# A change to a kernel

A Trainium2 kernel in Tile for eight cores. Each change is traced through the code before it is run; then its result is given, and at the end why.

## The inputs

From the reference program:

~~~python
kernel_name = 'mk_adj_resnorm_d2_adj_r2_7364a3'
~~~

The reference program's inputs, by name, type and shape, before any split over the cores:

~~~text
x: bfloat16 [16, 512, 512]
adj: bfloat16 [16, 512, 512]
L0_gnn_Wq: bfloat16 [512, 512]
L0_gnn_Wk: bfloat16 [512, 512]
L0_gnn_Wv: bfloat16 [512, 512]
L0_gnn_Wo: bfloat16 [512, 512]
L1_gnn_router_w: bfloat16 [512, 4]
L1_gnn_router_b: bfloat16 [4]
L1_gnn_expert_w: bfloat16 [4, 512, 512]
L1_gnn_bn_gamma: bfloat16 [4, 512]
L1_gnn_bn_beta: bfloat16 [4, 512]
~~~

## The kernel

This version passes the check below.

~~~python
import concourse.bass as bass
import concourse.replica_groups as rg
from concourse import mybir
from concourse.libnrt import PhysicalAddress
from concourse.masks import make_identity
AF = mybir.ActivationFunctionType
ALU = mybir.AluOpType
AX = mybir.AxisListType
F32 = mybir.dt.float32
BF = mybir.dt.bfloat16
I32 = mybir.dt.int32
ENG = mybir.EngineType
NB = 2
D = 512
C = 4
H = 16
SCALE = 512 ** -0.5
EPS = 1e-5
ALL = ("core_a", "core_b", "hbm")
def input_shard_spec():
    return {"x": (ALL, None, None), "adj": (ALL, None, None)}
def _phys(logical):
    return PhysicalAddress.from_phys(rg.logical_to_physical_core_id(logical, 0))
def _mask(a, b):
    return rg.get_dma_mask_from_physical(a.phys, b.phys)
def kernel(tc, ins, outs):
    nc = tc.nc
    out = outs[0]
    x, adj = ins["x"], ins["adj"]
    PS = bass.MemoryType.PSUM
    from contextlib import ExitStack
    with ExitStack() as st:
        const = st.enter_context(tc.tile_pool(name="const", bufs=1))
        big = st.enter_context(tc.tile_pool(name="big", bufs=1))
        work = st.enter_context(tc.tile_pool(name="work", bufs=6))
        small = st.enter_context(tc.tile_pool(name="small", bufs=8))
        psS = st.enter_context(tc.tile_pool(name="psS", bufs=3, space=PS))
        psO = st.enter_context(tc.tile_pool(name="psO", bufs=1, space=PS))
        psM = st.enter_context(tc.tile_pool(name="psM", bufs=1, space=PS))
        nc.scalar.preload_act_table_set("natural_log_exp_and_others")
        def nat(ap):
            return ap.rearrange("(c p) d -> p c d", p=128)
        xn = [big.tile([128, C, D], BF, name=f"xn{b}") for b in range(NB)]
        an = [big.tile([128, C, D], BF, name=f"an{b}", tag=f"an{b}") for b in range(NB)]
        wn = {k: big.tile([128, C, D], BF, name=f"wn_{k}", tag=f"wn_{k}") for k in "qkvo"}
        Wd = {k: nat(ins["L0_gnn_W" + k][:, :]) for k in "qkvo"}
        nc.sync.dma_start(out=xn[0][:], in_=nat(x[0]))
        for k in "qk":
            nc.sync.dma_start(out=wn[k][:], in_=Wd[k])
        nc.sync.dma_start(out=an[0][:], in_=nat(adj[0]))
        nc.sync.dma_start(out=wn["v"][:], in_=Wd["v"])
        nc.sync.dma_start(out=xn[1][:], in_=nat(x[1]))
        nc.sync.dma_start(out=an[1][:], in_=nat(adj[1]))
        nc.sync.dma_start(out=wn["o"][:], in_=Wd["o"])
        rw = const.tile([128, C, 4], BF, name="rw")
        rb = const.tile([128, 4], BF, name="rb")
        gb = const.tile([8, D], BF, name="gb")
        nc.gpsimd.dma_start(out=rw[:], in_=ins["L1_gnn_router_w"].rearrange("(c p) e -> p c e", p=128))
        nc.gpsimd.dma_start(
            out=rb[:], in_=ins["L1_gnn_router_b"].rearrange("(o e) -> o e", o=1).broadcast_to([128, 4]))
        nc.gpsimd.dma_start(out=gb[0:4, :], in_=ins["L1_gnn_bn_gamma"][:, :])
        nc.gpsimd.dma_start(out=gb[4:8, :], in_=ins["L1_gnn_bn_beta"][:, :])
        ident = const.tile([128, 128], BF, name="ident")
        make_identity(nc, ident[:])
        ones = const.tile([128, 32], BF, name="ones")
        nc.vector.memset(ones[:], 1.0)
        iota = const.tile([128, 4], F32, name="iota")
        for e in range(4):
            nc.vector.memset(iota[:, e:e + 1], float(e))
        WT = {k: const.tile([128, C, D], BF, name=f"WT_{k}") for k in "qkvo"}
        gbT = const.tile([128, C, 8], F32, name="gbT")
        xT = [big.tile([128, C, D], BF, name=f"xT{b}", tag=f"xT{b}") for b in range(NB)]
        aT = [big.tile([128, C, D], BF, name=f"aT{b}") for b in range(NB)]
        E = [big.tile([128, C, D], BF, name=f"E{b}") for b in range(NB)]
        QT = [big.tile([128, C, D], BF, name=f"QT{b}", tag=f"QT{b}") for b in range(NB)]
        KT = [big.tile([128, C, D], BF, name=f"KT{b}", tag=f"KT{b}") for b in range(NB)]
        V = [big.tile([128, C, D], BF, name=f"V{b}", tag=f"V{b}") for b in range(NB)]
        oT = [big.tile([128, C, D], BF, name=f"oT{b}") for b in range(NB)]
        x1 = [big.tile([128, C, D], BF, name=f"x1_{b}", tag=f"V{b}") for b in range(NB)]
        YT = [big.tile([128, C, D], BF, name=f"YT{b}", tag=f"xT{b}") for b in range(NB)]
        gT = [big.tile([128, C, D], BF, name=f"gT{b}", tag=f"an{b}") for b in range(NB)]
        We = [big.tile([128, C, D], BF, name=f"We{b}", tag="wn_" + "qk"[b]) for b in range(NB)]
        NST = 32
        stat = const.tile([128, NST], F32, name="stat")
        nc.vector.memset(stat[:], 0.0)
        oneh = [const.tile([128, 4], F32, name=f"oneh{b}") for b in range(NB)]
        eps = const.tile([128, 1], F32, name="eps")
        nc.vector.memset(eps[:], EPS)
        ones_f = const.tile([128, 128], F32, name="ones_f")
        nc.vector.memset(ones_f[:], 1.0)
        mode = ["S"]
        rot = [0]
        def bank(shape, dt, name):
            rot[0] += 1
            if mode[0] == "S" and rot[0] % 4:
                return psS.tile(shape, dt, name=name, tag="S")
            return psM.tile(shape, dt, name=name, tag="mm")
        def copy(eng, out, in_):
            if eng == "a":
                nc.scalar.copy(out=out, in_=in_)
            else:
                nc.vector.tensor_copy(out=out, in_=in_)
        def t_x(b, kc, eng="v"):
            tp = bank([128, D], BF, "tp")
            for c in range(C):
                nc.tensor.transpose(tp[:, c * 128:(c + 1) * 128], xn[b][:, c, kc * 128:(kc + 1) * 128], ident[:])
            copy(eng, xT[b][:, kc, :], tp[:])
        def t_adj(b, kc):
            tp = bank([128, D], BF, "tp")
            for c in range(C):
                nc.tensor.transpose(tp[:, c * 128:(c + 1) * 128], an[b][:, c, kc * 128:(kc + 1) * 128], ident[:])
            nc.scalar.activation(E[b][:, kc, :], tp[:], AF.Exp, scale=2.0)
            nc.vector.tensor_copy(out=aT[b][:, kc, :], in_=tp[:])
        def t_w(k, c, eng="v"):
            tp = bank([128, C, 128], BF, "tp")
            for kc in range(C):
                nc.tensor.transpose(tp[:, kc, :], wn[k][:, c, kc * 128:(kc + 1) * 128], ident[:])
            copy(eng, WT[k][:, :, c * 128:(c + 1) * 128], tp[:])
        def p_T(dst, w, b, g, eng="v"):
            ps = bank([128, D], F32, "pj")
            for kc in range(C):
                nc.tensor.matmul(ps[:], WT[w][:, kc, g * 128:(g + 1) * 128], xT[b][:, kc, :],
                                 start=kc == 0, stop=kc == C - 1)
            copy(eng, dst[:, g, :], ps[:])
        def p_V(b, mc):
            ps = bank([128, D], F32, "pj")
            for kc in range(C):
                nc.tensor.matmul(ps[:], xT[b][:, kc, mc * 128:(mc + 1) * 128], WT["v"][:, kc, :],
                                 start=kc == 0, stop=kc == C - 1)
            copy("v", V[b][:, mc, :], ps[:])
        cnt = [0]
        S_of, P_of = {}, {}
        def emit_S(u):
            b, g, mc = u
            S_of[u] = [psS.tile([128, 2, D], F32, name="S", tag="S") for _ in range(2)]
            for j in range(4):
                nc.tensor.matmul(S_of[u][j // 2][:, j % 2, :], KT[b][32 * j:32 * j + 32, g, mc * 128:(mc + 1) * 128],
                                 QT[b][32 * j:32 * j + 32, g, :], start=True, stop=True, tile_position=(32 * j, 0))
        def emit_exp(u):
            b, g, mc = u
            P = work.tile([128, C, D], BF, name="P", bufs=7)
            P_of[u] = P
            for hf in range(2):
                es = work.tile([128, 2, D], BF, name="es", bufs=3)
                nc.scalar.activation(es[:], S_of[u][hf][:], AF.Exp, scale=SCALE)
                ebc = E[b][:, mc, :].rearrange("p (o n) -> p o n", o=1).broadcast_to([128, 2, D])
                cnt[0] += 1
                eng = nc.gpsimd if cnt[0] % 3 == 0 else nc.vector
                eng.tensor_tensor(out=P[:, 2 * hf:2 * hf + 2, :], in0=es[:], in1=ebc, op=ALU.mult)
            del S_of[u]
        NH = D // 2
        def emit_PV(b, g, nh):
            os_ps = psO.tile([128, 2, NH], F32, name="os_ps")
            n0 = nh * NH
            for mc in range(C):
                for j in range(4):
                    h = 4 * g + j
                    nc.tensor.matmul(os_ps[32 * j:32 * j + 32, 0, :], V[b][:, mc, h * 32:(h + 1) * 32],
                                     P_of[(b, g, mc)][:, j, n0:n0 + NH],
                                     start=mc == 0, stop=False, tile_position=(0, 32 * j), skip_group_check=True)
                for j in range(4):
                    nc.tensor.matmul(os_ps[32 * j:32 * j + 32, 1, :], ones[:], P_of[(b, g, mc)][:, j, n0:n0 + NH],
                                     start=False, stop=mc == C - 1, tile_position=(0, 32 * j), skip_group_check=True)
            ln = work.tile([128, NH], F32, name="ln", bufs=2)
            nc.scalar.activation(ln[:], os_ps[:, 1, :], AF.Ln)
            nc.scalar.activation(ln[:], ln[:], AF.Exp, scale=-1.0)
            nc.vector.tensor_tensor(out=oT[b][:, g, n0:n0 + NH], in0=os_ps[:, 0, :], in1=ln[:], op=ALU.mult)
        def ln_from(ps, dst, eng="v"):
            s6 = small.tile([128, 6], F32, name="s6")
            nc.vector.bn_stats(out=s6[:], in_=ps[:])
            mv = small.tile([128, 2], F32, name="mv")
            nc.vector.bn_aggr(out=mv[:], in_=s6[:])
            r = small.tile([128, 2], F32, name="rs")
            nc.scalar.activation(r[:, 0:1], mv[:, 1:2], AF.Ln, bias=eps[:])
            nc.scalar.activation(r[:, 0:1], r[:, 0:1], AF.Exp, scale=-0.5)
            nc.vector.scalar_tensor_tensor(out=r[:, 1:2], in0=mv[:, 0:1], scalar=-1.0, in1=r[:, 0:1],
                                           op0=ALU.mult, op1=ALU.mult)
            if eng == "a":
                nc.scalar.activation(dst, ps[:], AF.Identity, scale=r[:, 0:1], bias=r[:, 1:2])
            else:
                nc.vector.tensor_scalar(out=dst, in0=ps[:], scalar1=r[:, 0:1], scalar2=r[:, 1:2],
                                        op0=ALU.mult, op1=ALU.add)
        def oproj(b, c):
            ps = bank([128, D], F32, "z")
            nc.tensor.matmul(ps[:], ident[:], xn[b][:, c, :], start=True, stop=False)
            for g in range(C):
                nc.tensor.matmul(ps[:], oT[b][:, g, c * 128:(c + 1) * 128], WT["o"][:, g, :],
                                 start=False, stop=g == C - 1)
            ln_from(ps, x1[b][:, c, :])
        def router(b):
            xm_ps = bank([128, C], F32, "xm_ps")
            for kc in range(C):
                for c in range(C):
                    nc.tensor.matmul(xm_ps[:, kc:kc + 1], x1[b][:, c, kc * 128:(kc + 1) * 128], ones[:, 0:1],
                                     start=c == 0, stop=c == C - 1)
            xm = small.tile([128, C], F32, name="xm")
            nc.vector.tensor_scalar(out=xm[:], in0=xm_ps[:], scalar1=1.0 / 512, scalar2=None, op0=ALU.mult)
            xr = small.tile([128, C, 4], F32, name="xr", bufs=2)
            nc.vector.tensor_tensor(out=xr[:], in0=rw[:],
                                    in1=xm[:].rearrange("p (c o) -> p c o", o=1).broadcast_to([128, C, 4]),
                                    op=ALU.mult)
            xs = small.tile([128, 4], F32, name="xs")
            nc.vector.tensor_reduce(out=xs[:], in_=xr[:].rearrange("p c e -> p e c"), axis=AX.X, op=ALU.add)
            return xs
        def router2(b, xs):
            sc_ps = bank([128, 4], F32, "sc_ps")
            nc.tensor.matmul(sc_ps[:], ones_f[:], xs[:], start=True, stop=True)
            sc = small.tile([128, 4], F32, name="sc")
            nc.vector.tensor_tensor(out=sc[:], in0=sc_ps[:], in1=rb[:], op=ALU.add)
            mx = small.tile([128, 1], F32, name="mx")
            nc.vector.tensor_reduce(out=mx[:], in_=sc[:], axis=AX.X, op=ALU.max)
            lt = small.tile([128, 4], F32, name="lt")
            nc.vector.tensor_scalar(out=lt[:], in0=sc[:], scalar1=mx[:], scalar2=100.0, op0=ALU.is_lt, op1=ALU.mult)
            nc.vector.tensor_tensor(out=lt[:], in0=lt[:], in1=iota[:], op=ALU.add)
            idx = stat[:, 16 + b:17 + b]
            nc.vector.tensor_reduce(out=idx, in_=lt[:], axis=AX.X, op=ALU.min)
            nc.vector.tensor_scalar(out=oneh[b][:], in0=iota[:], scalar1=idx, scalar2=None, op0=ALU.is_equal)
            ii = small.tile([1, 1], I32, name="ii")
            nc.vector.tensor_copy(out=ii[:], in_=stat[0:1, 16 + b:17 + b])
            rv = nc.sync.value_load(ii[0:1, 0:1], min_val=0, max_val=3)
            src = ins["L1_gnn_expert_w"].rearrange("e (c p) k -> p e c k", p=128)
            nc.sync.dma_start(out=We[b][:], in_=src[:, bass.ds(rv, 1), :, :].rearrange("p o c k -> p (o c) k"))
        def y_mm(b, kc):
            ps = bank([128, D], F32, "y")
            for c in range(C):
                nc.tensor.matmul(ps[:], x1[b][:, c, kc * 128:(kc + 1) * 128], aT[b][:, c, :],
                                 start=c == 0, stop=c == C - 1)
            nc.scalar.copy(out=YT[b][:, kc, :], in_=ps[:])
        def yw(b, k):
            ps = bank([128, D], F32, "yw")
            for dc in range(C):
                nc.tensor.matmul(ps[:], We[b][:, dc, k * 128:(k + 1) * 128], YT[b][:, dc, :],
                                 start=dc == 0, stop=dc == C - 1)
            s6 = small.tile([128, 6], F32, name="s6")
            nc.vector.bn_stats(out=s6[:], in_=ps[:])
            mv = small.tile([128, 2], F32, name="mv")
            nc.vector.bn_aggr(out=mv[:], in_=s6[:])
            o = b * 8 + k
            nc.vector.tensor_copy(out=stat[:, o:o + 1], in_=mv[:, 0:1])
            nc.vector.scalar_tensor_tensor(out=stat[:, o + 4:o + 5], in0=mv[:, 0:1], scalar=mv[:, 0:1],
                                           in1=mv[:, 1:2], op0=ALU.mult, op1=ALU.add)
            nc.scalar.copy(out=gT[b][:, k, :], in_=ps[:])
        def t_gb():
            tpg = bank([128, C, 8], BF, "tpg")
            for kc in range(C):
                nc.tensor.transpose(tpg[:, kc, :], gb[:, kc * 128:(kc + 1) * 128], ident[0:8, 0:8])
            nc.vector.tensor_copy(out=gbT[:], in_=tpg[:])
        jobs = []
        def job(key, cost, fn, *a):
            jobs.append((key, cost, fn, a))
        def QK(b, g, w=True):
            for k, dst in (("q", QT), ("k", KT)):
                if w:
                    job(("qk", b, g), 0.27, t_w, k, g)
            for k, dst in (("q", QT), ("k", KT)):
                job(("qk", b, g), 1.06, p_T, dst[b], k, b, g)
        for kc in range(C):
            job(("E", 0), 0.27, t_adj, 0, kc)
        for c in range(C):
            job(("V", 0), 0.27, t_w, "v", c)
        for mc in range(C):
            job(("V", 0), 1.06, p_V, 0, mc)
        for g in range(1, C):
            QK(0, g)
        for kc in range(C):
            job(("xT", 1), 0.27, t_x, 1, kc)
        QK(1, 0, False)
        for kc in range(C):
            job(("E", 1), 0.27, t_adj, 1, kc)
        for mc in range(C):
            job(("V", 1), 1.06, p_V, 1, mc)
        for g in range(1, C):
            QK(1, g, False)
        for c in range(C):
            job(("wo",), 0.27, t_w, "o", c)
        job(("gb",), 0.1, t_gb)
        for c in range(C):
            job(("o", 0), 1.3, oproj, 0, c)
        xs_of = {}
        def r1(b):
            xs_of[b] = router(b)
        def r2(b):
            router2(b, xs_of[b])
        job(("r", 0), 0.6, r1, 0)
        job(("y", 0), 1.06, y_mm, 0, 0)
        job(("r", 0), 0.1, r2, 0)
        for kc in range(1, C):
            job(("y", 0), 1.06, y_mm, 0, kc)
        for k in range(C):
            job(("yw", 0), 1.06, yw, 0, k)
        def pour(budget=None, upto=None):
            while jobs:
                if upto is not None:
                    if not any(k == upto for k, *_ in jobs):
                        return budget
                elif budget <= 0:
                    return budget
                _, cost, fn, a = jobs.pop(0)
                fn(*a)
                if budget is not None:
                    budget -= cost
            return budget
        units = [(b, g, mc) for b in range(NB) for g in range(C) for mc in range(C)]
        with tc.manual_schedule(engines={ENG.PE}):
            for kc in range(C):
                t_x(0, kc, "av"[kc % 2])
            for k in "qk":
                t_w(k, 0, "a" if k == "q" else "v")
            p_T(QT[0], "q", 0, 0, "a")
            p_T(KT[0], "k", 0, 0, "v")
            pour(upto=("E", 0))
            mode[0] = "M"
            emit_S(units[0])
            emit_exp(units[0])
            pv = []
            credit = 0.0
            for i, u in enumerate(units):
                b, g, mc = u
                if i + 1 < len(units):
                    nb, ng, nmc = units[i + 1]
                    pour(upto=("qk", nb, ng))
                    pour(upto=("E", nb))
                    emit_S(units[i + 1])
                    emit_exp(units[i + 1])
                if i + 3 < len(units):
                    pour(upto=("qk",) + units[i + 3][:2])
                if b == 0 or g < C - 1 or mc < C - 1:
                    credit = pour(min(credit, 0) + 0.95)
                if pv:
                    pour(upto=("V", pv[0][0]))
                    emit_PV(*pv.pop(0))
                if mc == C - 1:
                    pv += [(b, g, 0), (b, g, 1)]
            mode[0] = "S"
            while pv:
                emit_PV(*pv.pop(0))
                credit = pour(1.0)
            b = 1
            for c in range(C):
                oproj(b, c)
                pour(1.0)
            pour(upto=("yw", 0))
            xs = router(b)
            y_mm(b, 0)
            router2(b, xs)
            for kc in range(1, C):
                y_mm(b, kc)
            for k in range(C):
                yw(b, k)
        groups = [list(range(8))]
        every = const.tile([128, 8, NST], F32, name="every")
        with tc.collective(replica_groups=groups, shared_outs=[every[:]], sems=1) as cc:
            inc = cc.remote_dma_broadcast_einops(every[:], stat[:], remote_sem=cc.sems[0],
                                                 repeat="R p f -> S p R f")
            cc.wait_inc(cc.sems[0], inc, acquire=[every[:]])
        ab = [small.tile([128, 2, C], F32, name=f"ab{b}") for b in range(NB)]
        for b in range(NB):
            ga = small.tile([128, C, 4], F32, name="ga")
            gsel = small.tile([128, 2, C], F32, name="gsel")
            ohb = oneh[b][:].rearrange("p (o e) -> p o e", o=1).broadcast_to([128, C, 4])
            for t in range(2):
                nc.vector.tensor_tensor(out=ga[:], in0=gbT[:, :, 4 * t:4 * t + 4], in1=ohb, op=ALU.mult)
                nc.vector.tensor_reduce(out=gsel[:, t, :], in_=ga[:], axis=AX.X, op=ALU.add)
            w = small.tile([128, 8, 2], F32, name="w")
            nc.vector.tensor_scalar(out=w[:], in0=every[:, :, 16:18], scalar1=stat[:, 16 + b:17 + b], scalar2=None,
                                    op0=ALU.is_equal)
            wc = small.tile([128, 1], F32, name="wc")
            nc.vector.tensor_reduce(out=wc[:], in_=w[:], axis=AX.XY, op=ALU.add)
            nc.vector.tensor_scalar(out=wc[:], in0=wc[:], scalar1=1.0, scalar2=None, op0=ALU.max)
            nc.vector.reciprocal(out=wc[:], in_=wc[:])
            pr = small.tile([128, 8, 2, 8], F32, name="pr", bufs=1)
            nc.vector.tensor_tensor(
                out=pr[:], in0=every[:, :, 0:16].rearrange("p r (b k) -> p r b k", b=2),
                in1=w[:].rearrange("p r (b o) -> p r b o", o=1).broadcast_to([128, 8, 2, 8]), op=ALU.mult)
            sm = small.tile([128, 8], F32, name="sm")
            nc.vector.tensor_reduce(out=sm[:], in_=pr[:].rearrange("p r b k -> p k (r b)"), axis=AX.X, op=ALU.add)
            nc.vector.tensor_scalar(out=sm[:], in0=sm[:], scalar1=wc[:], scalar2=None, op0=ALU.mult)
            va = small.tile([128, C], F32, name="va")
            nc.vector.tensor_tensor(out=va[:], in0=sm[:, 0:4], in1=sm[:, 0:4], op=ALU.mult)
            nc.vector.tensor_tensor(out=va[:], in0=sm[:, 4:8], in1=va[:], op=ALU.subtract)
            nc.scalar.activation(va[:], va[:], AF.Ln, bias=eps[:])
            nc.scalar.activation(va[:], va[:], AF.Exp, scale=-0.5)
            nc.vector.tensor_tensor(out=ab[b][:, 0, :], in0=va[:], in1=gsel[:, 0, :], op=ALU.mult)
            nc.vector.tensor_tensor(out=va[:], in0=sm[:, 0:4], in1=ab[b][:, 0, :], op=ALU.mult)
            nc.vector.tensor_tensor(out=ab[b][:, 1, :], in0=gsel[:, 1, :], in1=va[:], op=ALU.subtract)
        NCH = 8
        fint = [big.tile([128, C, D], BF, name=f"fin{b}", tag=f"KT{b}") for b in range(NB)]
        fin = [fint[i // C][:, i % C, :] for i in range(NCH)]
        recv = [big.tile([128, 7, D], BF, name=f"recv{i}") for i in range(NCH)]
        for b in range(NB):
            yT = big.tile([128, C, D], BF, name="yT", tag=f"QT{b}")
            for k in range(C):
                nc.scalar.activation(yT[:, k, :], gT[b][:, k, :], AF.Relu,
                                     scale=ab[b][:, 0, k:k + 1], bias=ab[b][:, 1, k:k + 1])
            for c in range(C):
                ps = bank([128, D], F32, "z2")
                for k in range(C):
                    nc.tensor.matmul(ps[:, k * 128:(k + 1) * 128], yT[:, k, c * 128:(c + 1) * 128], ident[:],
                                     start=k == 0, stop=False)
                nc.tensor.matmul(ps[:], ident[:], x1[b][:, c, :], start=False, stop=True)
                ln_from(ps, fin[b * C + c])
        def orow(rank, i):
            b, c = divmod(i, C)
            return out[2 * rank + b, c * 128:(c + 1) * 128, :]
        with tc.collective(replica_groups=groups, shared_outs=[r[:] for r in recv], sems=NCH) as cc:
            for arm in tc.SwitchCoreId([ENG.Pool, ENG.SP, ENG.Activation], n=128):
                r = arm.logical % 8
                root = arm.logical - r
                dst = _phys(root)
                if r == 0:
                    cc.wait_entry_barrier(synchronizes=[])
                    for i in range(NCH):
                        nc.sync.dma_start(out=orow(0, i), in_=fin[i])
                    n_inc = sum(_mask(_phys(root + s), dst).bit_count() for s in range(1, 8))
                    for i in range(NCH):
                        cc.wait_inc(cc.sems[i], n_inc, acquire=[recv[i][:]])
                        for s in range(1, 8):
                            (nc.sync if s % 2 else nc.scalar).dma_start(out=orow(s, i), in_=recv[i][:, s - 1, :])
                else:
                    for i in range(NCH):
                        cc.remote_dma(recv[i][:, r - 1, :], fin[i], remote_sem=cc.sems[i], pid=dst.pnc,
                                      routing_id=dst.rid, dma_engine_mask=_mask(arm.pa, dst))
~~~

## The check

Each version is built for the chip and then run in the instruction-level simulator with its race detector on. The run must end, and the outputs must be finite and agree with the reference within bounds. A version can fail by a data race, a semaphore race, a deadlock, NaN or inf, wrong values, a read of memory that it has not written, or a refusal by the build. The simulator fills memory that was never written with NaN and refuses most reads of bytes that still belong to an earlier tile. Tile gives a tile its slot at its first write; tiles of one tag take their slots in the order in which the code first writes them, while other ready work may be reordered; a deadlock over slots is found when the kernel is built.

## Change 1, to the kernel above

~~~diff
--- before.py
+++ after.py
@@ -35,8 +35,7 @@
         work = st.enter_context(tc.tile_pool(name="work", bufs=6))
         small = st.enter_context(tc.tile_pool(name="small", bufs=8))
         psS = st.enter_context(tc.tile_pool(name="psS", bufs=3, space=PS))
-        psO = st.enter_context(tc.tile_pool(name="psO", bufs=1, space=PS))
-        psM = st.enter_context(tc.tile_pool(name="psM", bufs=1, space=PS))
+        psM = st.enter_context(tc.tile_pool(name="psM", bufs=2, space=PS))
         nc.scalar.preload_act_table_set("natural_log_exp_and_others")
         def nat(ap):
             return ap.rearrange("(c p) d -> p c d", p=128)
@@ -71,12 +70,16 @@
         gbT = const.tile([128, C, 8], F32, name="gbT")
         xT = [big.tile([128, C, D], BF, name=f"xT{b}", tag=f"xT{b}") for b in range(NB)]
         aT = [big.tile([128, C, D], BF, name=f"aT{b}") for b in range(NB)]
-        E = [big.tile([128, C, D], BF, name=f"E{b}") for b in range(NB)]
+        E = [big.tile([128, C, D], BF, name=f"E{b}", tag=f"E{b}") for b in range(NB)]
         QT = [big.tile([128, C, D], BF, name=f"QT{b}", tag=f"QT{b}") for b in range(NB)]
         KT = [big.tile([128, C, D], BF, name=f"KT{b}", tag=f"KT{b}") for b in range(NB)]
-        V = [big.tile([128, C, D], BF, name=f"V{b}", tag=f"V{b}") for b in range(NB)]
+        V = [big.tile([128, C, H, 33], BF, name=f"V{b}") for b in range(NB)]
+        on = [big.tile([128, C, D], BF, name=f"on{b}", tag="wn_" + "vo"[b]) for b in range(NB)]
+        rall = [const.tile([128, C, C, 4], F32, name=f"rall{b}") for b in range(NB)]
+        for b in range(NB):
+            nc.gpsimd.memset(V[b][:, :, :, 32:33], 1.0)
         oT = [big.tile([128, C, D], BF, name=f"oT{b}") for b in range(NB)]
-        x1 = [big.tile([128, C, D], BF, name=f"x1_{b}", tag=f"V{b}") for b in range(NB)]
+        x1 = [big.tile([128, C, D], BF, name=f"x1_{b}", tag=f"QT{b}") for b in range(NB)]
         YT = [big.tile([128, C, D], BF, name=f"YT{b}", tag=f"xT{b}") for b in range(NB)]
         gT = [big.tile([128, C, D], BF, name=f"gT{b}", tag=f"an{b}") for b in range(NB)]
         We = [big.tile([128, C, D], BF, name=f"We{b}", tag="wn_" + "qk"[b]) for b in range(NB)]
@@ -109,8 +112,8 @@
             tp = bank([128, D], BF, "tp")
             for c in range(C):
                 nc.tensor.transpose(tp[:, c * 128:(c + 1) * 128], an[b][:, c, kc * 128:(kc + 1) * 128], ident[:])
-            nc.scalar.activation(E[b][:, kc, :], tp[:], AF.Exp, scale=2.0)
             nc.vector.tensor_copy(out=aT[b][:, kc, :], in_=tp[:])
+            nc.scalar.activation(E[b][:, kc, :], aT[b][:, kc, :], AF.Exp, scale=2.0)
         def t_w(k, c, eng="v"):
             tp = bank([128, C, 128], BF, "tp")
             for kc in range(C):
@@ -127,7 +130,7 @@
             for kc in range(C):
                 nc.tensor.matmul(ps[:], xT[b][:, kc, mc * 128:(mc + 1) * 128], WT["v"][:, kc, :],
                                  start=kc == 0, stop=kc == C - 1)
-            copy("v", V[b][:, mc, :], ps[:])
+            copy("v", V[b][:, mc, :, 0:32], ps[:].rearrange("p (h d) -> p h d", d=32))
         cnt = [0]
         S_of, P_of = {}, {}
         def emit_S(u):
@@ -138,33 +141,35 @@
                                  QT[b][32 * j:32 * j + 32, g, :], start=True, stop=True, tile_position=(32 * j, 0))
         def emit_exp(u):
             b, g, mc = u
-            P = work.tile([128, C, D], BF, name="P", bufs=7)
+            P = work.tile([128, C, D], BF, name="P", bufs=6)
             P_of[u] = P
             for hf in range(2):
                 es = work.tile([128, 2, D], BF, name="es", bufs=3)
                 nc.scalar.activation(es[:], S_of[u][hf][:], AF.Exp, scale=SCALE)
                 ebc = E[b][:, mc, :].rearrange("p (o n) -> p o n", o=1).broadcast_to([128, 2, D])
                 cnt[0] += 1
-                eng = nc.gpsimd if cnt[0] % 3 == 0 else nc.vector
+                eng = nc.gpsimd if cnt[0] % 8 in (2, 5, 7) else nc.vector
                 eng.tensor_tensor(out=P[:, 2 * hf:2 * hf + 2, :], in0=es[:], in1=ebc, op=ALU.mult)
             del S_of[u]
-        NH = D // 2
-        def emit_PV(b, g, nh):
-            os_ps = psO.tile([128, 2, NH], F32, name="os_ps")
-            n0 = nh * NH
-            for mc in range(C):
+        def emit_PV(b, g, np_):
+            os_ps = psM.tile([128, 2, 4, 33], F32, name="os_ps", tag="mm")
+            for i in range(2):
                 for j in range(4):
-                    h = 4 * g + j
-                    nc.tensor.matmul(os_ps[32 * j:32 * j + 32, 0, :], V[b][:, mc, h * 32:(h + 1) * 32],
-                                     P_of[(b, g, mc)][:, j, n0:n0 + NH],
-                                     start=mc == 0, stop=False, tile_position=(0, 32 * j), skip_group_check=True)
-                for j in range(4):
-                    nc.tensor.matmul(os_ps[32 * j:32 * j + 32, 1, :], ones[:], P_of[(b, g, mc)][:, j, n0:n0 + NH],
-                                     start=False, stop=mc == C - 1, tile_position=(0, 32 * j), skip_group_check=True)
-            ln = work.tile([128, NH], F32, name="ln", bufs=2)
-            nc.scalar.activation(ln[:], os_ps[:, 1, :], AF.Ln)
-            nc.scalar.activation(ln[:], ln[:], AF.Exp, scale=-1.0)
-            nc.vector.tensor_tensor(out=oT[b][:, g, n0:n0 + NH], in0=os_ps[:, 0, :], in1=ln[:], op=ALU.mult)
+                    n0 = (2 * np_ + i) * 128
+                    for mc in range(C):
+                        nc.tensor.matmul(os_ps[:, i, j, :], P_of[(b, g, mc)][:, j, n0:n0 + 128],
+                                         V[b][:, mc, 4 * g + j, :], start=mc == 0, stop=mc == C - 1)
+            r = rall[b][:, g, 2 * np_:2 * np_ + 2, :]
+            nc.vector.reciprocal(out=r, in_=os_ps[:, :, :, 32])
+            nc.vector.tensor_tensor(
+                out=on[b][:, 2 * np_:2 * np_ + 2, g * 128:(g + 1) * 128].rearrange("p c (h d) -> p c h d", d=32),
+                in0=os_ps[:, :, :, 0:32],
+                in1=r.rearrange("p c (h o) -> p c h o", o=1).broadcast_to([128, 2, 4, 32]), op=ALU.mult)
+        def t_o(b, g):
+            tp = bank([128, D], BF, "tp")
+            for c in range(C):
+                nc.tensor.transpose(tp[:, c * 128:(c + 1) * 128], on[b][:, c, g * 128:(g + 1) * 128], ident[:])
+            copy("v", oT[b][:, g, :], tp[:])
         def ln_from(ps, dst, eng="v"):
             s6 = small.tile([128, 6], F32, name="s6")
             nc.vector.bn_stats(out=s6[:], in_=ps[:])
@@ -267,12 +272,12 @@
         QK(1, 0, False)
         for kc in range(C):
             job(("E", 1), 0.27, t_adj, 1, kc)
+        for c in range(C):
+            job(("V", 1), 0.27, t_w, "o", c)
         for mc in range(C):
             job(("V", 1), 1.06, p_V, 1, mc)
         for g in range(1, C):
             QK(1, g, False)
-        for c in range(C):
-            job(("wo",), 0.27, t_w, "o", c)
         job(("gb",), 0.1, t_gb)
         for c in range(C):
             job(("o", 0), 1.3, oproj, 0, c)
@@ -329,13 +334,17 @@
                 if pv:
                     pour(upto=("V", pv[0][0]))
                     emit_PV(*pv.pop(0))
+                    if len(pv) == 0:
+                        jobs.insert(0, (("t", pb, pg), 0.27, t_o, (pb, pg)))
                 if mc == C - 1:
                     pv += [(b, g, 0), (b, g, 1)]
+                    pb, pg = b, g
             mode[0] = "S"
             while pv:
                 emit_PV(*pv.pop(0))
                 credit = pour(1.0)
             b = 1
+            t_o(1, C - 1)
             for c in range(C):
                 oproj(b, c)
                 pour(1.0)
@@ -388,7 +397,7 @@
         fin = [fint[i // C][:, i % C, :] for i in range(NCH)]
         recv = [big.tile([128, 7, D], BF, name=f"recv{i}") for i in range(NCH)]
         for b in range(NB):
-            yT = big.tile([128, C, D], BF, name="yT", tag=f"QT{b}")
+            yT = big.tile([128, C, D], BF, name="yT", tag=f"E{b}")
             for k in range(C):
                 nc.scalar.activation(yT[:, k, :], gT[b][:, k, :], AF.Relu,
                                      scale=ab[b][:, 0, k:k + 1], bias=ab[b][:, 1, k:k + 1])
~~~

### Trace

1. Diff, hunk by hunk.
- Pools: `psO` is dropped and `psM` goes from 1 to 2 bufs.
- Tiles: `E` gets the tag `E{b}`. `V` becomes `[128, C, H, 33]` with no shared tag, and GpSimd memsets its column 32. `on[b]` joins `wn_v`/`wn_o`. `rall` is new. `x1` moves to `QT{b}`.
- `t_adj`: the Exp reads `aT` instead of PSUM.
- `p_V`: writes 16 blocks of 32 columns.
- `emit_exp`: `P` goes from 7 to 6 bufs, and GpSimd takes 3 of every 8 products.
- `emit_PV`: rewritten with queries on partitions. `t_o` is new.
- Jobs: `t_w("o")` moves under key `("V", 1)`. `t_o` is inserted at the front of `jobs`, with one explicit `t_o(1, C - 1)`.
- `yT` moves from `QT{b}` to `E{b}`.

2. Space. An S tile `[128, 2, D]` F32 is 4096 bytes, two banks, so 3 bufs take 6 banks; `psM` takes 2, for 8 of 8. `os_ps` is 2·4·33·4 = 1056 bytes, one bank. In SBUF, `V` grows 128 bytes per tile (256 in all) and `rall` adds 512. `P` gives back 4096 and `ln` 2048. The total falls.

3. New PV arithmetic. For `(i, j)`, lhsT is `P_of[(b, g, mc)][:, j, n0:n0 + 128]` (keys on partitions, 128 queries) and rhs is `V[b][:, mc, 4 * g + j, :]` with 33 columns. The output is 128 queries × 33, where column 32 is the sum of P because of the ones column. With np_=0, n0 is 0 and 128; with np_=1, 256 and 384. This equals the old ones matmul and its division.

4. Do the eight accumulation groups in one bank damage each other? Each `start=mc == 0` clears bits for the whole bank on all quadrants. The Trainium skill's PSUM page says `first_mm` clears the bits but not the data, and that the harm falls on a group still open. Here mc is the innermost loop, so group (0,0) has had its fourth matmul before (0,1) starts. The earlier columns keep their finished data.

5. Vector operands. `reciprocal(out=r, in_=os_ps[:, :, :, 32])` has shape [128,2,4] on both sides, with PSUM as the only tensor input. The product reads in0 from PSUM and in1 from SBUF, so the limit of one PSUM tensor input holds. Output and inputs are [128,2,4,32], four dims. The GpSimd operands are `V`, `es`, `E` and `P`, all SBUF. A bf16 `V` row of 66 bytes keeps starts 2-byte aligned, which satisfies element alignment.

6. Who writes `V` before the first read? The memset writes column 32 of every (c, h), and `p_V` writes columns 0:32 for its mc. `pour(upto=("V", pv[0][0]))` precedes `emit_PV`, so all four mc are written. `x1` no longer shares this slot.

7. `on[0]` in `wn_v`. Its first write is in `emit_PV(0, 0, 0)` at i=4, after `pour(upto=("V", 0))` has emitted every `t_w("v")` read. `on[1]` in `wn_o` is first written at i=20, after key `("V", 1)`, which now contains the `t_w("o")` reads. Without that move PE would wait on transposes placed later; the moved job closes it.

8. `x1[0]` in `QT0`. The last reader of `QT[0]` is `emit_S(units[15])` at i=14. Could `oproj(0)` be poured earlier? Jobs ahead of it after E0 cost 5.32 + 7.98 + 1.08 + 2.12 + 1.08 + 5.32 + 6.36 + 0.1 = 29.36. Budget by i=14 is about 15×0.95 = 14.25, and the forced pours by then reach only `("qk", 1, 0)`. So `oproj(0)` comes later. `x1[1]` comes after the loop. `yT` on `E{b}` follows every `emit_exp`.

9. `t_o` timing. Pairs are pushed at i=4g+3, popped at 4g+4 and 4g+5, and the insert happens when `pv` empties, with pb, pg naming that group. Group (0,3) is inserted at i=17, ahead of the `oproj(0)` jobs, because they are still queued and the insert is at index 0. Group (1,2) is inserted at i=29. If i=30 has no budget and i=31 is skipped, is it lost? `pour(1.0)` in the tail loop takes the front job, so it runs before `oproj(1)`. Group (1,3) is the explicit call, after both its PVs. Every `oT[b]` block is written before it is read.

10. `t_o` layout. `on[b][:, c, g*128:...]` is [query, 4 heads×32]; its transpose gives [head·32+d, query] at columns c·128, as `oproj` expects. Both np_ calls have filled all four c.

11. `P` with 6 slots. At i=5 `emit_exp(unit 6)` comes before `emit_PV(0, 0, 1)`, which is the last reader of units 0–3. Units 0–6 make seven live tiles, one too many. Does this lock? P(6) must wait for that PV. On PE, held in program order, the work between is `emit_S(6)`, poured jobs, then the PV.
- `emit_S(6)` is S tiles 12 and 13, needing slots of tiles 9 and 10, that is exp of unit 4 second half and unit 5 first half.
- Those use es numbers 9 and 10, for which the release of es 6 and 7 (unit 3) is enough, hence P(3) is enough.
- The poured p_T and t_w need `psM` slots freed by copies that read no P. The PV needs units 0–3 and a `psM` slot.
Nothing before the PV needs P(6).

12. Could the multiply for P(6) sit ahead of those copies on Vector? It has no slot until the releases of units 0–3 are scheduled, and other ready Vector work may be reordered, so copies go ahead. `es` for unit 6 holds two of three slots, and the next claimant is unit 7, after the PV in PE order. A middle trip, i=21 with unit 22 against PV(1,0,1), has the same shape; the poured jobs there are p_T and their copies. The last case, unit 30 against PV(1,2,1) at i=29, may have `oproj(0)`, router or `y_mm` before it; these read `oT[0]`, `x1[0]` and `aT[0]`, no P. The result is a stall only.

13. `t_adj`. The Exp now reads `aT[b][:, kc, :]` just written by Vector; Tile orders that pair. The transpose was already bf16, so the values do not change. `psM` tiles share two banks, and each Vector read follows the matmuls into its bank.

14. Collectives: `stat`, `every`, `fin`, `recv` and their waits are unchanged; `fin` keeps `KT{b}`, whose readers end with the S matmuls.

15. Weighing: no fault was found. The riskiest point is the sixth `P` slot, closed by `emit_PV(*pv.pop(0))` standing on PE before anything that needs the waiting tile. Next is `on[1]` in `wn_o`, closed by `job(("V", 1), 0.27, t_w, "o", c)`. The forecast is that the version should pass.

Verdict before the run: it passes the check (chance of passing: 84 in 100).

### Result

The version passed the check.

## Why change 1 passed

A near version deadlocked:

~~~text
concourse.bass_interp.DeadlockException: Deadlock detected!
Tile on1_166 (needed by I-1129, InstTensorTensor from kernel.py::164) is waiting for a slot of tag 'wn_o' of pool 'big' (bufs=1); all of that tag's slots are held by wn_o_120.
If the tiles on a line above must be live at the same time, raise bufs= for their tag or give some of them another tag.
Core 0, ins I-1198, InstMatmult from kernel.py::171 deadlocked waiting for instruction I-1129, InstTensorTensor from kernel.py::164 to complete in instruction I-1198
Core 0, ins I-1199, InstMatmult from kernel.py::171 deadlocked waiting for instruction I-1129, InstTensorTensor from kernel.py::164 to complete in instruction I-1199
[cut]
~~~

From that version to this one:

~~~diff
--- before.py
+++ after.py
@@ -273,10 +273,10 @@
         for kc in range(C):
             job(("E", 1), 0.27, t_adj, 1, kc)
+        for c in range(C):
+            job(("V", 1), 0.27, t_w, "o", c)
         for mc in range(C):
             job(("V", 1), 1.06, p_V, 1, mc)
         for g in range(1, C):
             QK(1, g, False)
-        for c in range(C):
-            job(("wo",), 0.27, t_w, "o", c)
         job(("gb",), 0.1, t_gb)
         for c in range(C):
~~~

The easiest break is `on[1]`, which takes tag `wn_o`, a tag with one slot still held by the loaded `wn["o"]`. Its first write is the product in `emit_PV(1, 0, 0)`, popped at i=20. That write can take the slot only once every `t_w("o")` transpose has read `wn["o"]`, and those transposes run on PE in program order.

The line that keeps this right is `job(("V", 1), 0.27, t_w, "o", c)`, queued before the `p_V` jobs of batch 1. `pour(upto=("V", pv[0][0]))` must therefore emit all four before the PV. In fact the budgeted `credit = pour(min(credit, 0) + 0.95)` has already emitted them at i=11 and i=12, and `pour(upto=("qk",) + units[i + 3][:2])` at i=17 would force out any still left on its way to `("qk", 1, 1)`.

In the near version the four jobs stood under `("wo",)`, after `QK(1, 3)`. At i=21 the loop inserts `t_o(1, 0)` at the front of `jobs`, ahead of them. PE then stops at transposes that read `on[1]` while the transposes that would free `wn_o` stand behind.

The message says this: on1_166, needed by I-1129, waits for `wn_o`, held by wn_o_120, and I-1198 and I-1199 wait for I-1129. The message does not name those two by function, but counting from the hunk header `+141,35` puts the product of `emit_PV` at line 164 and the transpose of `t_o` at line 171. The deciding rule comes from the message and the code: with one slot, the last reader of the old tile must not stand behind work that needs the new one.

On a chip. No chip run of this version is shown, and a pass in the simulator leaves that open.

The trace in hindsight. The forecast was right. Step 7 decided it: it put the first write of `on[1]` at i=20, named the moved `t_w("o")` jobs as what frees the slot, and foresaw PE waiting on transposes placed later. The near version's message confirms that.

Recounted: 29.36 of job cost ahead of `oproj(0)`, 14.25 of budget by i=14, 256 bytes of growth in `V` and 512 for `rall`, and S tiles 12 and 13 against 9 and 10.

The pass settles, at the build, the doubt of steps 11 and 12 over seven live `P` tiles on six slots. Step 12's claim that copies go ahead of the waiting product rested on reordering, not on a printed line.

To carry over. When a new tile is given the single-slot tag of a loaded weight, check that every job reading that weight is emitted on PE before the first work that needs the new tile, including jobs inserted at the front of the queue.
